# A change to a kernel

A Trainium2 kernel in raw Bass. Each change is traced through the code before it is run; then its result is given, and at the end why.

## The inputs

From the reference program:

~~~python
kernel_name = 'mk_perceiver_d2_seqx_r2_5acb4f'
~~~

The reference program's inputs, by name, type and shape:

~~~text
x: float32 [32, 32, 512]
ctx_1024: float32 [32, 257, 512]
L0_xattn_Wq: float32 [512, 512]
L0_xattn_bq: float32 [512]
L0_xattn_Wk: float32 [512, 512]
L0_xattn_bk: float32 [512]
L0_xattn_Wv: float32 [512, 512]
L0_xattn_bv: float32 [512]
L0_xattn_Wo: float32 [512, 512]
L0_xattn_bo: float32 [512]
L0_attn_Wq: float32 [512, 512]
L0_attn_Wk: float32 [512, 512]
L0_attn_Wv: float32 [512, 512]
L0_attn_gate_w: float32 [512, 512]
L0_attn_gate_b: float32 [512]
L0_attn_p_w: float32 [512, 512]
L0_attn_p_b: float32 [512]
L0_attn_out_w: float32 [512, 512]
L0_attn_out_b: float32 [512]
L0_attn_clock_w: float32 [512, 16]
L0_attn_clock_b: float32 [16]
L0_attn_ln1_g: float32 [512]
L0_attn_ln1_b: float32 [512]
L0_attn_ln2_g: float32 [512]
L0_attn_ln2_b: float32 [512]
L0_attn_mlp_w1: float32 [512, 2048]
L0_attn_mlp_b1: float32 [2048]
L0_attn_mlp_w2: float32 [2048, 512]
L0_attn_mlp_b2: float32 [512]
L0_ffn_Wg: float32 [512, 2048]
L0_ffn_bg: float32 [2048]
L0_ffn_Wu: float32 [512, 2048]
L0_ffn_bu: float32 [2048]
L0_ffn_Wd: float32 [2048, 512]
L0_ffn_bd: float32 [512]
L0_ffn_Wq: float32 [512, 512]
L0_ffn_keys: float32 [4, 64, 2, 64]
L0_ffn_down_embed: float32 [2048, 512]
L0_ffn_up_embed: float32 [2048, 512]
L1_xattn_ln_g: float32 [512]
L1_xattn_ln_b: float32 [512]
L1_xattn_Wq: float32 [512, 1024]
L1_xattn_Wkv: float32 [512, 2048]
L1_xattn_Wm: float32 [512, 1024]
L1_xattn_Wo: float32 [1024, 512]
L1_xattn_bo: float32 [512]
L1_attn_A: float32 [128]
L1_attn_Wb: float32 [512, 128]
L1_attn_bb: float32 [128]
L1_attn_Wc: float32 [128, 512]
L1_attn_bc: float32 [512]
L1_attn_Wd: float32 [512, 512]
L1_attn_bd: float32 [512]
L1_attn_Wdelta: float32 [512, 128]
L1_attn_bdelta: float32 [128]
L1_ffn_fast_b: float32 [16, 16]
L1_ffn_w_fc: float32 [2048, 512]
L1_ffn_w_proj: float32 [512, 2048]
L1_ffn_u: float32 [2048, 16]
L1_ffn_v: float32 [16, 512]
L1_ffn_gate: float32 []
~~~

## The kernel

This version passes the check below. Parts that the changes do not touch are left out, as marked.

~~~python
import numpy as np
import concourse.bass as bass
from concourse import mybir
from contextlib import ExitStack
B, L, D = 32, 32, 512
N = B * L
M = 257
KT_ = D // 128
TT = N // 128
C2 = N // 512
F = 2048
NQ = F // 512
TOPK = int(2 * np.log(L))
NKEYS, NEXP, PH = 64, 2048, 4
# ... lines 15 to 19 left out
PAIRS = B // 2
GROUPS = [(w, half) for w in ("dk", "dv", "dq") for half in range(2)]
# ... lines 22 to 58 left out
TABLE_AT, at = {}, 0
# ... lines 60 to 68 left out
COLUMN_AT, at = {}, 0
# ... lines 70 to 73 left out
def perceiver(nc, dram, out):
# ... lines 75 to 80 left out
    with ctx:
        def sb(name, shape, dt=f32):
            return ctx.enter_context(nc.sbuf_tensor(name, shape, dt))
        def sem(name):
            return ctx.enter_context(nc.semaphore(name))
        consts = sb("consts", [128, TABLE_COLS])
        cols = sb("cols", [128, COLUMN_COLS])
        def tab(name, rows=128):
            a, n = TABLE_AT[name]
            return consts[0:rows, a:a + n]
        def col(name, i=0, rows=128):
            a = COLUMN_AT[name] + i
            return cols[0:rows, a:a + 1]
        XT = sb("XT", [128, 4, N])
        small = sb("small", [128, 64])
        moments = sb("moments", [128, 96])
        scales = sb("scales", [128, 80])
# ... lines 98 to 103 stand in the diff
                return until_last.enter_context(nc.sbuf_tensor(name, shape, f32))
            Y = shared("Y", [128, 4, N])
            XN = shared("XN", [128, 4, N])
            H = shared("H", [128, 2, 4, N])
            arena = shared("arena", [128, 6, 4, 512])
            RN = 18048
            R = shared("R", [128, RN])
        def over(n):
            until_last.enter_context(nc.sbuf_tensor(f"skip{len(skips)}", [128, n], f32))
            skips.append(n)
        skips = []
        with ExitStack() as until_last:
            def part(name, shape):
                return until_last.enter_context(nc.sbuf_tensor(name, shape, f32r))
            y_low = part("y_low", [128, 4, N])
            y_high = part("y_high", [128, 4, N])
# ... lines 120 to 124 left out
        with ExitStack() as until_last:
            def shared_r(name, shape):
                return until_last.enter_context(nc.sbuf_tensor(name, shape, f32r))
# ... lines 128 to 148 left out
        with ExitStack() as until_last:
            def rounded_part(name, shape):
                return until_last.enter_context(nc.sbuf_tensor(name, shape, f32r))
# ... lines 152 to 159 left out
        with ExitStack() as until_last:
            def small_ints(name, shape):
                return until_last.enter_context(nc.sbuf_tensor(name, shape, mybir.dt.bfloat16))
# ... lines 163 to 167 left out
        with ExitStack() as until_last:
            over(28672 + 4608)
            count_tab = small_ints("count_tab", [128, TT, NQ * 4 * PH * 2])
            over(1024)
            rank_tab = small_ints("rank_tab", [128, TT, PH * NKEYS * 2])
# ... lines 173 to 177 left out
        def region(spec, base=R, limit=RN):
            got, at = {}, 0
            for name, shape in spec:
                n = int(np.prod(shape))
                ap = base[:, at:at + n]
                if len(shape) == 2:
                    ap = ap.rearrange("p (a b) -> p a b", a=shape[0])
                elif len(shape) == 3:
                    ap = ap.rearrange("p (a b c) -> p a b c", a=shape[0], b=shape[1])
                got[name] = ap
                at += n
            assert at <= limit, (at, limit)
            return got
        banks = [ctx.enter_context(nc.psum_tensor(f"bank{i}", [128, 512], f32)) for i in range(8)]
        act_bank_full, act_bank_free = sem("act_bank_full"), sem("act_bank_free")
        dve_bank_full, dve_bank_free = sem("dve_bank_full"), sem("dve_bank_free")
# ... lines 194 to 199 left out
        act_step, dve_step, pool_step = sem("act_step"), sem("dve_step"), sem("pool_step")
        in_consts, in_xT, in_xtm, in_ctx32 = sem("in_consts"), sem("in_xT"), sem("in_xtm"), sem("in_ctx32")
        in_small = sem("in_small")
        xn_tile = sem("xn_tile")
        a_std, a_var = sem("a_std"), sem("a_var")
        cx_ready, top_ready, topexp_ready = sem("cx_ready"), sem("top_ready"), sem("topexp_ready")
        w_ready, w_stored, m_loaded, mt_ready, m_zero = (sem("w_ready"), sem("w_stored"), sem("m_loaded"),
                                                         sem("mt_ready"), sem("m_zero"))
        n_var, n_std = sem("n_var"), sem("n_std")
# ... lines 209 to 215 stand in the diff
            "e_a", "e_sp", "e_cum", "e_exp", "e_hh", "e_wd", "e_wdb", "f_abs", "f_rs", "f_round", "f_tern",
            "f_vhi", "f_vlo", "f_yhi", "f_hi", "f_q", "f_lo", "f_zhi", "n_plain")}
        class Units:
            def __init__(self, banks):
                self.banks, self.at, self.n = banks, {}, 0
            def new(self, key):
                assert key not in self.at, key
                self.at[key] = self.n
                self.n += 1
                return self.n - 1
        UA, UV = Units(banks[0:4]), Units(banks[4:8])
        loads, slot_of, load_no, uses = [], {}, {}, [0] * 6
# ... lines 228 to 237 left out
        def rows4(w, r0=0, c0=0, nc_=512):
            return dram[w][r0:r0 + 512, c0:c0 + nc_].rearrange("(k p) n -> p k n", p=128)
# ... lines 240 to 284 left out
        RA = region([("m", (TT, 128)), ("mt", (TT, 128)), ("qs", (2, 512)), ("C", (1, 8)), ("cx", (8, 4)),
                     ("st", (8, 6)), ("mv", (8, 2)), ("cr", (1, 32)), ("v8", (1, 8)), ("i8", (1, 8)), ("e8", (1, 8)),
                     ("fi8", (1, 8)),
                     ("eq", (6, 32)), ("w2", (2, 32)), ("bias", (2, 512))])
        xtm, ctm = XN[:, :, :].rearrange("p a b -> p (a b)").rearrange("p (t d) -> p t d", t=8), \
            Y[:, :, :].rearrange("p a b -> p (a b)").rearrange("p (t d) -> p t d", t=8)
        ctxT32 = Y
        VA = H[:, 0].rearrange("p a b -> p (a b)").rearrange("p (t d) -> p t d", t=8)
        first_keys = R[:, 16896:17408]
        def first_high_of(i):
            return first_high[:, i] if i < 2 else late_high[:, i - 2]
        NS = region([("st", (TT, 6)), ("mv", (TT, 2)), ("std", (1, TT)), ("std1", (1, TT)), ("ratio", (1, TT)), ("warm", (1, 1))],
# ... lines 297 to 309 stand in the diff
        RD = region([("tail", (8, 128)), ("vtail", (1, 1024)), ("pt", (4, 512))], base=R2, limit=4096)
        RD["vt"] = Y[:, :, :]
        kts = [R[:, 5152 * i:5152 * i + 5152].rearrange("p (o i m) -> p o i m", o=8, i=2) for i in range(2)]
        last_rows = R[:, 9248:10272]
        RDm = region([("m256", (8, 32))], base=R[:, 14400:15592], limit=1192)
        RDa = region([("p", (4, 612)), ("kv", (2, 8, 64))], base=arena[:, 2:4, :, :].rearrange("p s a b -> p (s a b)"), limit=4096)
        XNf = XN[:, :, :].rearrange("p a b -> p (a b)")
        RDx = region([("o", (8, CT)), ("q", (2, 8, 64)), ("ptail", (1, 512)), ("aot", (2, 256))], base=XNf, limit=4096)
        OUT1 = RDx["o"]
        stage_out = [R[:, 5152:5152 + 4096].rearrange("p (b o t) -> p b o t", b=PAIRS, o=4),
                     XNf.rearrange("p (b o t) -> p b o t", b=PAIRS, o=4)]
        norms = H[:, 0, 2, 0:128]
        gate_buf, p_buf = [H[:, 1, 0, :], H[:, 1, 3, :]], [H[:, 1, 1, :], RB["p2"][:, 0, :]]
        first_out = [RB["lg"][:, 0, :], gate_buf[0], p_buf[0], H[:, 1, 2, :]]
        EE = [RC["sim"][:, 0:4].rearrange("p t n -> p (t n)"), RC["sim"][:, 4:8].rearrange("p t n -> p (t n)"),
# ... lines 325 to 374 left out
        def normed(eng, l, c):
            eng.wait_ge(act_bank_free, UA.at[("feat", l, c, 3)] + 1)
        def b1_order(j):
            return [(o, c) for c in range(C2) for o in range(4)] if j == 0 else [(o, c) for o in range(4) for c in range(C2)]
        def ch(c):
            return slice(512 * c, 512 * c + 512)
        def cs(cc):
            return slice(CT * cc, CT * cc + CT)
        def tl(t):
            return slice(128 * t, 128 * t + 128)
        block = ctx.enter_context(nc.Block())
        @block.tensor
        def _(pe):
            stage = [0]
            mm = nc.tensor.matmul
# ... lines 390 to 394 left out
            def open_act(key):
                u = UA.new(key)
                if u >= 4:
                    pe.wait_ge(act_bank_free, u - 3)
                return UA.banks[u % 4]
            def open_dve(key):
                u = UV.new(key)
                if u >= 4:
                    pe.wait_ge(dve_bank_free, u - 3)
                return UV.banks[u % 4]
            def on_act(key):
                pe.wait_ge(act_bank_free, UA.at[key] + 1)
            def on_dve(key):
                pe.wait_ge(dve_bank_free, UV.at[key] + 1)
# ... lines 409 to 414 left out
            def linear(bank, w, cols_, x, xc, more=False):
                for k in range(4):
                    last = mm(bank, w[:, k, cols_], x[:, k, xc], start=(k == 0), stop=(k == 3 and not more))
                return last
# ... lines 419 to 424 left out
            def features(l, c, key="feat"):
                if c:
                    on_dve(("lt", l, 7))
                else:
                    on_act(("lt", l, 3))
                for k in range(4):
                    b = open_act((key, l, c, k))
                    for i in range(4):
                        last = nc.tensor.transpose(b[:, tl(i)], LNS[l]["z"](4 * c + i)[:, tl(k)], tab("ident"))
                    last.then_inc(act_bank_full, 1)
# ... lines 435 to 448 left out
            for t in range(TT):
                pe.wait_ge(S["a_xn"] if t % 2 else xn_tile, t // 2 + 1)
                transformed("ldq", xtm, t)
            for t in range(TT):
# ... lines 453 to 456 left out
                for i, (name, high, low) in enumerate((("qf", lq_high, lq_low), ("kf", lk_high, lk_low))):
                    pe.wait_ge(S["a_wlo"], i + 1)
# ... lines 459 to 464 left out
            def values_of(t):
                pe.wait_ge(S["a_clo"], t // 4 + 1)
                b = open_act(("av", t))
                three(b[:, :], (lambda k: ctx_high[:, k, tl(t)], lambda k: first_high_of(2)[:, k, :]),
                      (lambda k: y_low[:, k, tl(t)], lambda k: first_low[:, 2, k, :])).then_inc(act_bank_full, 1)
            pe.wait_ge(S["a_wlo"], 3)
# ... lines 471 to 529 left out
            def rotations(o):
                for i, w in enumerate(("bq", "bk")):
                    for c in range(C2):
                        on_act((w, o, c))
                        b = open_dve(("r" + w, o, c))
                        mm(b[:, :], tab("rot"), H[:, 0, i, ch(c)], start=True, stop=True).then_inc(dve_bank_full, 1)
# ... lines 536 to 556 left out
            def gate_unit(o, c):
                b = open_dve(("bg", o, c))
                linear(b[:, :], W("bg"), tl(o), XN, ch(c)).then_inc(dve_bank_full, 1)
# ... lines 560 to 672 left out
            def split_linear(b, name, o, high, low, c, new=False):
                n = piece_no[(name, o)]
                pe.wait_ge(S["w_low"], n + 1)
                for k in range(4):
                    if new:
                        pe.wait_ge(S["x_low"], 4 * c + k + 1)
                    wh, wl = piece_high[:, n % PIECES, k, :], piece_low[:, n % PIECES, k, :]
                    for i, (w_, x_) in enumerate(((wh, high), (wh, low), (wl, high))):
                        last = mm(b[:, :], w_, x_[:, k, ch(c)], start=(k == 0 and i == 0), stop=(k == 3 and i == 2))
                return last
            def down(name, j, ready, first, then=None):
                for c in range(C2):
                    pe.wait_ge(ready, first + 8 * j + (4 * c + 4 if (name, j) == ("b2", 0) else 7 + c))
                    for o in range(4):
                        b = open_dve((name, j, c, o))
                        split_linear(b, (name, j), o, hid_high, hid_low, c).then_inc(dve_bank_full, 1)
                        if c == C2 - 1:
                            piece_used[piece_no[((name, j), o)]] = (dve_bank_full, UV.n)
# ... lines 691 to 702 stand in the diff
            features(2, 0)
# ... lines 704 to 725 stand in the diff
                        b = open_act(("cg", j, o, c))
                        split_linear(b, ("cg", j), o, y_high, y_low, c).then_inc(act_bank_full, 1)
                        b = open_dve(("cu", j, o, c))
                        split_linear(b, ("cu", j), o, y_high, y_low, c).then_inc(dve_bank_full, 1)
                    piece_used[piece_no[(("cg", j), o)]] = (act_bank_full, UA.n)
                    piece_used[piece_no[(("cu", j), o)]] = (dve_bank_full, UV.n)
                down("cd", j, S["h_low"], 32)
            released["pieces"] = (dve_bank_full, UV.n)
            pe.wait_ge(S["c_y"], 4 * C2)
            STEPS, LEAD, LAG = TT * NQ, 3, 5
            def factors_in(n):
# ... lines 737 to 740 left out
                linear(b[:, :], W(("ce", j)), tl(t % 4), Y, ch(t // 4)).then_inc(act_bank_full, 1)
                if t == TT - 1:
                    free_after_act(("ce", j))
            def factor_rows(n):
                j, t = n // TT, n % TT
                pe.wait_ge(S["c_p"], n + 1)
# ... lines 747 to 750 left out
            def factors_out(n):
# ... lines 752 to 763 left out
                else:
                    linear(b[:, :], W(("cf", j)), tl(t % 4), SJ[j % 3], ch(t // 4)).then_inc(dve_bank_full, 1)
# ... lines 766 to 898 left out
            for pr in range(PAIRS):
                b0, b1 = 2 * pr, 2 * pr + 1
# ... lines 901 to 974 left out
            four = [(i, c) for i in range(2) for c in range(C2)]
# ... lines 976 to 1058 left out
        def _(act):
            end_stage, step = common(act, act_step)
            fn = nc.scalar.activation
            def unit(key):
                u = UA.at[key]
                act.wait_ge(act_bank_full, u + 1)
                return UA.banks[u % 4]
            def copy_out(dst, src):
                fn(dst, src, ACT.Copy).then_inc(act_bank_free, 1)
# ... lines 1068 to 1082 left out
            def features(l, c, dst=None, key="feat"):
                spec = LNS[l]
                for k in range(4):
                    b = unit((key, l, c, k))
                    x = (spec["dst"] if dst is None else dst)[:, k, ch(c)]
                    if spec["g"] and dst is None:
                        fn(x, b[:, :], ACT.Identity, scale=col(spec["g"], k), bias=col(spec["b"], k)).then_inc(act_bank_free, 1)
                    else:
                        copy_out(x, b[:, :])
# ... lines 1092 to 1098 left out
            def first_weight_high(i):
                name = ("aq", "ak", "av", "ao")[i]
                act.wait_ge(slot_full[slot_of[name]], 16 * load_no[name])
                fn(first_high_of(i), W(name), ACT.Copy).then_inc(S["a_whi"], 1)
# ... lines 1103 to 1110 left out
            for t in range(TT):
                b = transformed("ldk", t)
                fn(lk_high[:, :, tl(t)], b[:, :].rearrange("p (k n) -> p k n", k=4), ACT.Copy).then_inc(S["a_khi"], 1)
            act.wait_ge(a_var, 1)
            fn(small[:, 0:8], RA["mv"][:, :, 1], ACT.Sqrt, bias=tab("eps")).then_inc(a_std, 1)
            act.wait_ge(S["a_nm"], 1)
            for t in range(1, TT, 2):
                fn(xtm[:, t, :], xtm[:, t, :], ACT.Identity, scale=small[:, t:t + 1], bias=small[:, 8 + t:9 + t]).then_inc(S["a_xn"], 1)
            first_weight_high(0)
            for t in range(TT):
                b = transformed("ldq", t)
                fn(lq_high[:, :, tl(t)], b[:, :].rearrange("p (k n) -> p k n", k=4), ACT.Copy).then_inc(S["a_qhi"], 1)
                if t == 1:
                    first_weight_high(1)
            for t in range(TT):
                act.wait_ge(act_bank_full, UA.at[("qf", t)] + 1)
                if t in (1, 2):
                    act.wait_ge(S["a_ctx"], 16)
                    fn(ctx_high[:, :, ch(t - 1)], ctxT32[:, :, ch(t - 1)], ACT.Copy).then_inc(S["a_chi"], 1)
                elif t in (3, 4):
                    first_weight_high(t - 1)
            act.wait_ge(act_bank_free, UA.at[("qf", TT - 1)] + 1)
# ... lines 1133 to 1138 left out
            for c in range(C2):
                for k in range(4):
                    fn(lk_high[:, k, ch(c)], unit(("agg", c, k))[:, :], ACT.Identity, bias=col("L0_xattn_bv", k)
                       ).then_inc(S["a_ahi"], 1)
# ... lines 1143 to 1146 left out
            def gate_half(o, c):
                fn(gate_buf[o % 2][:, ch(c)], unit(("bg", o, c))[:, :], ACT.Identity, bias=col("L0_attn_gate_b", o)
                   ).then_inc(act_bank_free, 1)
            def power_half(o, c):
                b = unit(("bp", o, c))
                fn(p_buf[o % 2][:, ch(c)], b[:, :], ACT.Identity, bias=col("L0_attn_p_b", o)).then_inc(act_bank_free, 1)
            deviations(0, 1)
            for c in range(C2):
# ... lines 1155 to 1158 left out
                fn(RB["ck"][0:16, 0, ch(c)], b[0:16, :], ACT.Identity, bias=col("clock_b", 0, 16)).then_inc(act_bank_free, 1)
                gate_half(0, c)
            act.wait_ge(act_bank_free, UA.at[("clock", C2 - 1)] + 1)
# ... lines 1162 to 1166 left out
            def gates_in(o):
                if o < 2:
                    act.wait_ge(act_bank_free, UA.at[("bg", o, C2 - 1)] + 1)
# ... lines 1170 to 1177 left out
            def score_exponentials(o):
                for h in range(4):
                    b = unit(("s", o, h))
                    fn(RB["p"][:, h, :], b[:, 0:256], ACT.Exp, scale=32 ** -0.5).then_inc(act_bank_free, 1)
# ... lines 1182 to 1188 left out
            def queries_keys(o):
                for i, w in enumerate(("bq", "bk")):
                    for c in range(C2):
                        b = unit((w, o, c))
                        fn(H[:, 0, 2 + i, ch(c)], b[:, :], ACT.Square).then_inc(S["b_sq"], 1)
                        copy_out(H[:, 0, i, ch(c)], b[:, :])
            def norm_roots(o):
                fn(norms, unit(("n", o))[:, 0:128], ACT.Sqrt).then_inc(act_bank_free, 1)
# ... lines 1197 to 1236 left out
            def normed_high(c, k):
                act.wait_ge(act_bank_free, UA.at[("feat", 1, c, k)] + 1)
                fn(xn_high[:, k, ch(c)], XN[:, k, ch(c)], ACT.Copy).then_inc(S["x_high"], 1)
            def inputs(c):
                for k in range(4):
                    b = unit(("feat", 1, c, k))
                    fn(XN[:, k, ch(c)], b[:, :], ACT.Identity, scale=col(LNS[1]["g"], k), bias=col(LNS[1]["b"], k)
                       ).then_inc(act_bank_free, 1)
# ... lines 1245 to 1256 left out
            for j in range(NQ):
                for i, (o, c) in enumerate(b1_order(j)):
                    n = 8 * j + i
                    b = unit(("b1", j, o, c))
                    if n >= 2:
                        act.wait_ge(S["h_low"], n - 1)
                    fn(hid_raw[:, n % 2], b[:, :], ACT.Gelu, bias=col("L0_attn_mlp_b1", 4 * j + o)).then_inc(act_bank_free, 1)
                    act.wait_ge(act_bank_free, UA.at[("b1", j, o, c)] + 1)
                    fn(hid_high[:, o, ch(c)], hid_raw[:, n % 2], ACT.Copy).then_inc(S["h_high"], 1)
                    if n == 2:
                        inputs(1)
                        for m in range(4, PIECES):
# ... lines 1269 to 1291 stand in the diff
                    act.wait_ge(S["c_fac"], n + 1)
                if n >= 3:
                    act.wait_ge(S["c_mul"], n - 2)
                into = EE[n % 3].rearrange("p (x h y b) -> p x h y b", x=4, h=PH, b=2)
                for h in range(PH):
                    for x in range(4 if h == PH - 1 else 0, 8):
                        last = fn(into[:, x // 2, h, :, x % 2], RC["Ey"][:, t, h, :], ACT.Copy,
                                  scale=RC["Ex"][:, t, h, 8 * j + x:8 * j + x + 1])
                last.then_inc(S["c_ee"], 1)
            def exponentials_of(t):
                act.wait_ge(S["c_topin"], t + 1)
                fn(RT["rep"], RT["rep"], ACT.Exp)
                fn(RT["sd"], RT["sd"], ACT.Exp).then_inc(S["c_topexp"], 1)
            def hidden_high(u):
                j, o, c = u // 8, u // 2 % 4, u % 2
                vrow(("cu", j, o, c))
                fn(hid_high[:, o, ch(c)], RC["s"][:, u % 4, :], ACT.Copy).then_inc(S["h_high"], 1)
            for j in range(NQ):
                for o in range(4):
                    for c in range(C2):
# ... lines 1312 to 1317 left out
                        fn(RC["s"][:, u % 4, :], b[:, :], ACT.Silu, bias=col("L0_ffn_bg", 4 * j + o)
                           ).then_inc(act_bank_free, 1)
# ... lines 1320 to 1334 left out
            def hidden(j, t):
                b = unit(("ce", j, t))
                fn(SJ[j % 3][:, t % 4, ch(t // 4)], b[:, :], ACT.Silu).then_inc(act_bank_free, 1)
# ... lines 1338 to 1340 left out
            act.wait_ge(dve_bank_full, UV.at[("cd", 3, C2 - 1, 3)] + 1)
# ... lines 1342 to 1344 left out
            for n in range(4, TT * NQ):
# ... lines 1346 to 1350 left out
                elif j < NQ:
                    if j >= 3 and t == 0:
                        act.wait_ge(dve_bank_full, UV.at[("cf", j - 3, TT - 1)] + 1)
                    hidden(j, t)
            act.wait_ge(S["d_last"], 16)
            fn(last_high[:, :, :], last_raw, ACT.Copy).then_inc(S["d_lhi"], 1)
            act.wait_ge(dve_bank_full, UV.at[("cf", 1, TT - 1)] + 1)
            for h in range(2):
                act.wait_ge(slot_full[slot_of[("dm", h)]], 16 * load_no[("dm", h)])
                fn(wmh[:, h], W(("dm", h)), ACT.Copy).then_inc(S["d_whi"], 1)
# ... lines 1361 to 1363 left out
            fn(cth[:, :, :, :], ct_first, ACT.Copy).then_inc(S["d_chi"], 1)
            features(3, 0)
            end_stage()
            def split_high(pr):
                act.wait_ge(S["d_ct"], 32 * (pr + 1))
                act.wait_ge(act_bank_full, UA.at[("mem", pr - 1, OT1 - 1)] + 1)
                fn(cth[:, :, :, :], ct, ACT.Copy).then_inc(S["d_chi"], 1)
# ... lines 1371 to 1375 left out
            def d_piece_high(n):
                if n < 4 * len(GROUPS):
# ... lines 1378 to 1381 left out
                    fn(dp_high[:, n % 4], W(name)[:, :, tl(n % 4)], ACT.Copy).then_inc(S["d_phi"], 1)
            def exponentials(bb):
                for g in range(4):
# ... lines 1385 to 1387 left out
                    if bb >= 2:
                        act.wait_ge(dve_bank_full, UV.at[("ptail", bb // 2 - 1)] + 1)
                    else:
                        act.wait_ge(S["d_zero"], 2)
                    fn(RDa["p"][:, g, 320 * (bb % 2):320 * (bb % 2) + 289], b[:, 0:289], ACT.Exp, bias=small[:, 16 + x:17 + x], scale=HD1 ** -0.5,
                       accum_out=small[:, 24 + x:25 + x]).then_inc(act_bank_free, 1)
# ... lines 1394 to 1399 left out
            fn(dx_high[:, :, ch(0)], XN[:, :, ch(0)], ACT.Copy).then_inc(S["d_xhi"], 1)
# ... lines 1401 to 1403 left out
            for c, more in ((1, (7,)),):
                features(3, c)
                normed(act, 3, c)
                fn(dx_high[:, :, ch(c)], XN[:, :, ch(c)], ACT.Copy).then_inc(S["d_xhi"], 1)
# ... lines 1408 to 1426 left out
            for pr in range(PAIRS):
                b0, b1 = 2 * pr, 2 * pr + 1
# ... lines 1429 to 1445 left out
            act.wait_ge(act_bank_free, UA.at[("lt", 4, 3)] + 1)
# ... lines 1447 to 1454 left out
            for c in range(C2):
# ... lines 1456 to 1458 left out
                fn(RE["z"][:, 0, ch(c)], b[:, :], ACT.Identity, bias=col("L1_attn_bdelta")).then_inc(act_bank_free, 1)
# ... lines 1460 to 1517 left out
        def _(dve):
            end_stage, step = common(dve, dve_step)
            v = nc.vector
            def unit(key):
                u = UV.at[key]
                dve.wait_ge(dve_bank_full, u + 1)
                return UV.banks[u % 4]
            def on_act(key):
                dve.wait_ge(act_bank_free, UA.at[key] + 1)
# ... lines 1527 to 1643 left out
            dve.wait_ge(dve_bank_free, UV.at["corr"] + 1)
# ... lines 1645 to 1659 left out
            for c in range(C2):
                for k in range(4):
                    dve.wait_ge(S["a_ahi"], 4 * c + k + 1)
                    b = UA.banks[UA.at[("agg", c, k)] % 4]
                    v.scalar_tensor_tensor(lk_low[:, k, ch(c)], b[:, :], col("L0_xattn_bv", k), lk_high[:, k, ch(c)].bitcast(f32),
                                           ALU.add, ALU.subtract).then_inc(act_bank_free, 1)
# ... lines 1666 to 1679 left out
            dve.wait_ge(act_bank_full, UA.at[("feat", 0, C2 - 1, 3)] + 1)
# ... lines 1681 to 1691 left out
            def gates(o):
# ... lines 1693 to 1705 left out
                for c in range(C2):
                    b = unit(("ck", o, c))
                    v.tensor_tensor(p[:, ch(c)], b[:, :], p[:, ch(c)], ALU.mult).then_inc(dve_bank_free, 1)
                if 0 < o < 3:
                    for c in range(C2):
                        v.tensor_scalar(gate_buf[(o + 1) % 2][:, ch(c)], unit(("bg", o + 1, c))[:, :], col("L0_attn_gate_b", o + 1), None, ALU.add
                                        ).then_inc(dve_bank_free, 1)
# ... lines 1713 to 1723 left out
            def rotate(o):
                cos = tab("cos").unsqueeze(1).to_broadcast([128, B, L])
                for w, t_, x in (("bq", t0, q), ("bk", t1, k)):
                    for c in range(C2):
                        b = unit(("r" + w, o, c))
                        v.tensor_tensor(t_[:, ch(c)].rearrange("p (b l) -> p b l", **byb),
                                        b[:, :].rearrange("p (b l) -> p b l", **byb),
                                        tab("sin").unsqueeze(1).to_broadcast([128, 16, L]), ALU.mult).then_inc(dve_bank_free, 1)
# ... lines 1732 to 1744 left out
            def spread_norm(o):
                for c in range(C2):
                    for i, x in enumerate((q, k)):
                        b = unit(("n", o, i, c))
                        v.tensor_tensor(x[:, ch(c)], b[:, :], x[:, ch(c)], ALU.mult).then_inc(dve_bank_free, 1)
            def normalise(o):
                for u in range(4):
# ... lines 1752 to 1754 left out
                    v.tensor_tensor(RB["out"][:, 2 * u:2 * u + 2, :].rearrange("p t (h n) -> p (t h) n", n=32), b[:, :, 0:32],
                                    den.unsqueeze(2).to_broadcast([128, 8, 32]), ALU.mult).then_inc(dve_bank_free, 1)
# ... lines 1757 to 1776 left out
            for c in range(C2):
                for o in range(4):
# ... lines 1779 to 1781 left out
                    v.scalar_tensor_tensor(Y[:, o, ch(c)], b[:, :], col("L0_attn_out_b", o), Y[:, o, ch(c)], ALU.add, ALU.add
                                           ).then_inc(dve_bank_free, 1)
                    if (o, c) == (0, 1):
                        statistics(1, 0)
            def inputs_low(c):
                for k in range(4):
                    dve.wait_ge(S["x_high"], 4 * c + k + 1)
                    v.tensor_tensor(xn_low[:, k, ch(c)], XN[:, k, ch(c)], xn_high[:, k, ch(c)].bitcast(f32), ALU.subtract
                                    ).then_inc(S["x_low"], 1)
# ... lines 1791 to 1798 left out
            for j in range(NQ):
                for i, (o, c) in enumerate(b1_order(j)):
                    n = 8 * j + i
                    dve.wait_ge(S["h_high"], n + 1)
                    v.tensor_tensor(hid_low[:, o, ch(c)], hid_raw[:, n % 2], hid_high[:, o, ch(c)].bitcast(f32), ALU.subtract
                                    ).then_inc(S["h_low"], 1)
                    if n == 2:
                        inputs_low(1)
                        for m in range(4, PIECES):
                            split_low(m)
                    elif n in (4, 5):
                        rows = ch(n - 4)
# ... lines 1811 to 1823 stand in the diff
                on_act(("sim", t))
                for n in range(8):
                    sim = RC["sim"][:, t, 64 * n:64 * n + 64]
                    last = v.max(RT["tv"][:, n, :], sim)
                step(last)
            def route_places(t):
                for n in range(8):
                    sim = RC["sim"][:, t, 64 * n:64 * n + 64]
                    last = v.max_index(RT["ti"][:, n, :].bitcast(u32), RT["tv"][:, n, :], sim)
# ... lines 1833 to 1847 left out
            def route_chosen(t):
# ... lines 1849 to 1851 left out
                v.tensor_tensor(RT["sd"], RC["sim"][:, t, :].rearrange("p (n k) -> p n k", n=8),
                                RT["tv"][:, :, 0:1].to_broadcast([128, 8, 64]), ALU.subtract).then_inc(S["c_topin"], 1)
# ... lines 1854 to 1874 left out
            def route_factors(t):
# ... lines 1876 to 1878 left out
                dve.wait_ge(S["c_topexp"], t + 1)
# ... lines 1880 to 1889 left out
                v.tensor_tensor(RC["Ex"][:, t], RT["sd"][:, 0:4, 0:32], rz.to_broadcast([128, PH, 32]), ALU.mult
                                ).then_inc(S["c_fac"], 1)
# ... lines 1892 to 1896 left out
            def spread(j, t):
                n = TT * j + t
                if n < TT:
                    dve.wait_ge(S["c_fac"], n + 1)
                if n:
                    dve.wait_ge(S["c_p"], n)
# ... lines 1903 to 1910 left out
                dve.wait_ge(S["c_ee"], n + 1)
                v.tensor_tensor(flat, chosen[:, :], EE[n % 3], ALU.mult).then_inc(S["c_mul"], 1)
                dve.wait_ge(S["c_mul"], n + 1)
                step(v.tensor_tensor(by_head[:, :, 0:2], by_head[:, :, 0:2], by_head[:, :, 2:4], ALU.add))
                pj = RC["pj"][:, t % 2, :]
                if n >= 2:
                    dve.wait_ge(dve_bank_full, UV.at[("pt", (n - 2) // TT, (n - 2) % TT)] + 1)
# ... lines 1918 to 1921 left out
                last.then_inc(S["c_p"], 1)
            def weigh(j, t):
# ... lines 1924 to 1926 left out
                v.tensor_tensor(x, b[:, :].rearrange("p (e n) -> p e n", e=4), x, ALU.mult).then_inc(dve_bank_free, 1)
# ... lines 1928 to 1932 left out
            for j in range(NQ):
                for o in range(4):
                    for c in range(C2):
# ... lines 1936 to 1941 left out
                        v.scalar_tensor_tensor(RC["s"][:, u % 4, :], b[:, :], col("L0_ffn_bu", 4 * j + o), RC["s"][:, u % 4, :],
                                               ALU.add, ALU.mult).then_inc(dve_bank_free, 1)
# ... lines 1944 to 1966 left out
            def from_factors(n):
                j, t = n // TT, n % TT
                if n >= STEPS - 4:
                    b = unit(("cf", j, t))
                    v.tensor_tensor(XT[:, :, tl(t)], b[:, :].rearrange("p (o n) -> p o n", o=4), XT[:, :, tl(t)], ALU.add
                                    ).then_inc(dve_bank_free, 1)
                else:
                    add_to_stream(("cf", j, t), t % 4, t // 4)
            def memory_low(h):
                dve.wait_ge(S["d_whi"], h + 1)
                v.tensor_tensor(wml[:, h], W(("dm", h)), wmh[:, h].bitcast(f32), ALU.subtract).then_inc(S["d_wlo"], 1)
# ... lines 1978 to 1988 left out
            v.tensor_tensor(last_low[:, :, :], last_raw, last_high[:, :, :].bitcast(f32), ALU.subtract).then_inc(S["d_llo"], 1)
# ... lines 1990 to 2051 left out
            for pr in range(PAIRS):
                b0, b1 = 2 * pr, 2 * pr + 1
# ... lines 2054 to 2122 left out
            for c in range(C2):
                b = unit(("bb", c))
                v.scalar_tensor_tensor(bbar[:, ch(c)], b[:, :], col("L1_attn_bb"), dl[:, ch(c)], ALU.add, ALU.mult
                                       ).then_inc(dve_bank_free, 1)
# ... lines 2127 to 2133 left out
            dve.wait_ge(dve_bank_free, UV.at[("bb", C2 - 1)] + 1)
# ... lines 2135 to 2140 left out
            v.tensor_tensor(v_parts[:, 1], vT, v_parts[:, 0].bitcast(f32), ALU.subtract).then_inc(S["f_vlo"], 1)
# ... lines 2142 to 2149 left out
            def inputs_low(c):
                if c:
                    on_act(("ff", 0, 0, 2))
                for k in range(4):
                    dve.wait_ge(S["f_yhi"], 4 * c + k + 1)
                    b = UA.banks[UA.at[("feat", 5, c, k)] % 4]
                    v.tensor_tensor(Yl[:, k, ch(c)], b[:, :], Yh[:, k, ch(c)].bitcast(f32), ALU.subtract).then_inc(act_bank_free, 1)
# ... lines 2157 to 2159 left out
            def low_rank(c):
                dve.wait_ge(S["f_zhi"], c + 1)
                v.scalar_tensor_tensor(Z2[32:48, ch(c)], UA.banks[UA.at[("z2", c)] % 4][32:48, :],
                                       cols[32:48, COLUMN_AT["gate"]:COLUMN_AT["gate"] + 1], Z2[32:48, ch(c)].bitcast(f32),
                                       ALU.mult, ALU.subtract).then_inc(act_bank_free, 1)
# ... lines 2165 to 2170 left out
            def f_add(j, c):
                for o in range(4):
                    x = XT[:, o, ch(c)]
                    v.scalar_tensor_tensor(x, unit(("fp", j, c, o))[:, :], SCALE["s"][:, 0, 16 + o:17 + o], x, ALU.mult, ALU.add
                                           ).then_inc(dve_bank_free, 1)
# ... lines 2176 to 2194 left out
        def _(pool):
# ... lines 2196 to 2202 left out
            pool.wait_ge(dve_bank_full, UV.at[("cu", NQ - 1, 3, C2 - 1)] + 1)
            pool.wait_ge(S["h_low"], 32 + 8 * NQ)
            for c in range(C2):
                for k in range(4):
                    g.tensor_tensor(Y[:, k, ch(c)], y_high[:, k, ch(c)].bitcast(f32), y_low[:, k, ch(c)].bitcast(f32), ALU.add
                                    ).then_inc(S["c_y"], 1)
# ... lines 2209 to 2213 left out
            pool.wait_ge(act_bank_free, UA.at["m256"] + 1)
            for pr in range(PAIRS):
# ... lines 2216 to 2220 left out
                if pr:
                    pool.wait_ge(dve_bank_full, UV.at[("vtail", pr - 1, 1)] + 1)
# ... lines 2223 to 2236 left out
        def _(sp):
# ... lines 2238 to 2248 left out
            sp.dma_start(ctm, dram["ctx32"]).then_inc(in_ctx32, 16)
            sp.dma_start(consts[:, :], dram["tables"]).then_inc(in_consts, 16)
            sp.dma_start(cols[:, :], dram["columns"]).then_inc(in_consts, 16)
            sp.dma_start(xtm, dram["x_tokens"]).then_inc(in_xtm, 16)
            for i in range(2):
                sp.dma_start(RA["bias"][:, i, :], dram["first_bias"][i:i + 1, :].to_broadcast([128, D])).then_inc(in_small, 16)
            load(0)
            load(1)
            sp.wait_ge(dve_bank_full, UV.at[("ldk", TT - 1)] + 1)
            sp.wait_ge(act_bank_full, UA.at[("ldk", TT - 2)] + 1)
            sp.dma_start(ctxT32[:, :, :], dram["ctx32T"]).then_inc(S["a_ctx"], 16)
            load(2)
            load(3)
            sp.dma_start(XT[:, :, :], dram["xT"].rearrange("(k p) n -> p k n", p=128)).then_inc(in_xT, 16)
# ... lines 2263 to 2272 left out
            load(6)
            load(7)
            sp.wait_ge(act_bank_full, UA.at[("av", TT - 1)] + 1)
            load(5)
            load(8)
            load(4)
            sp.dma_start(RB["cw"], dram["L0_attn_clock_w"].rearrange("(k p) n -> p k n", p=128)).then_inc(in_small, 16)
            sp.wait_ge(stage_done, 4)
# ... lines 2281 to 2292 stand in the diff
                    slot_last.update({s_: "pieces" for s_ in range(2, 6)})
                load(i)
            two = dram["ctxT"].rearrange("(k p) (b m) -> p k b m", p=128, m=M)
            def load_ct(pr, dst):
                for i in range(2):
                    sp.dma_start(dst[:, :, i, :], two[:, :, 2 * pr + i, 0:256]).then_inc(S["d_ct"], 16)
            spill = dram["spill"]
            def load_pair(pr):
# ... lines 2301 to 2318 left out
            for g_, name in enumerate(GROUPS):
                load(at_ + g_)
                w, half = name
                sp.wait_ge(act_bank_free, UA.at[(w, half, 3, C2 - 1)] + 1)
# ... lines 2323 to 2349 left out
            sp.wait_ge(dve_bank_full, UV.at[("mem", PAIRS - 1, 3)] + 1)
            sp.dma_start(e_delta_b, dram["L1_delta_b"].rearrange("(k p) n -> p k n", p=128)).then_inc(S["e_wdb"], 16)
            load_block(1)
            sp.dma_start(e_d, rows4("L1_attn_Wd")).then_inc(S["e_wd"], 16)
# ... lines 2354 to 2357 left out
            sp.dma_start(u_raw[0:LR, :], dram["uT"]).then_inc(in_small, 16)
            sp.dma_start(RE["wc"][:, 0, :], dram["L1_attn_Wc"]).then_inc(in_small, 16)
            sp.dma_start(vT, dram["vT"].rearrange("(k p) n -> p k n", p=128)).then_inc(in_small, 16)
            sp.dma_start(FB, dram["fast_bT"]).then_inc(in_small, 16)
            for n in (3, 5, 6):
                load_block(n)
            rows_out = out.rearrange("(k p) n -> p k n", p=128)
            for c in range(C2):
                for o in range(4):
                    sp.wait_ge(dve_bank_free, UV.at[("fp", NQ - 1, c, o)] + 1)
                    sp.dma_start(rows_out[:, o, ch(c)], XT[:, o, ch(c)]).then_inc(out_stored, 16)
# ... lines 2369 to 2375 stand in the diff
    got = {k: a[k] for k in _PLAIN}
    x = a["x"].reshape(N, D)
    got["x_tokens"] = np.ascontiguousarray(x.reshape(TT, 128, D).transpose(1, 0, 2))
    got["xT"] = np.ascontiguousarray(x.T)
    heads = a["ctx_1024"][:, 0:L, :].reshape(N, D)
    got["ctx32"] = np.ascontiguousarray(heads.reshape(TT, 128, D).transpose(1, 0, 2))
    got["ctx32T"] = np.ascontiguousarray(heads.T.reshape(4, 128, N).transpose(1, 0, 2))
    got["ctxT"] = np.ascontiguousarray(a["ctx_1024"].reshape(B * M, D).T)
    got["ctx_lastT"] = np.ascontiguousarray(a["ctx_1024"][:, M - 1, :].T)
    got["tables"] = np.concatenate([TABLES[k] for k in TABLES], axis=1)
    columns = np.zeros((128, COLUMN_COLS), np.float32)
    for name, n in COLUMNS:
# ... lines 2388 to 2392 left out
        else:
            columns[:, at_:at_ + n] = a[name].reshape(n, 128).T
    got["columns"] = columns
    got["first_bias"] = np.zeros((2, D), np.float32)
    for i, name in enumerate(("L0_xattn_bq", "L0_xattn_bk")):
        got["first_bias"][i] = a[name]
    keys = a["L0_ffn_keys"]
    kb = np.zeros((128, 4, 128), np.float32)
    for part in range(2):
        for h in range(4):
# ... lines 2403 to 2408 stand in the diff
    got["up_rows"] = np.ascontiguousarray(paired(a["L0_ffn_up_embed"]))
    got["L1_delta_b"] = np.ascontiguousarray(np.concatenate([a["L1_attn_Wdelta"], a["L1_attn_Wb"]], axis=1))
    got["w_fcT"] = np.ascontiguousarray(a["L1_ffn_w_fc"].T)
    got["w_projT"] = np.ascontiguousarray(a["L1_ffn_w_proj"].T)
    got["w_fc"], got["w_proj"] = a["L1_ffn_w_fc"], a["L1_ffn_w_proj"]
    got["vT"] = np.ascontiguousarray(a["L1_ffn_v"].T)
    got["fast_bT"] = np.zeros((16, 80), np.float32)
    got["uT"] = np.zeros((80, F), np.float32)
    for i in range(3):
        got["fast_bT"][:, 32 * i:32 * i + 16] = a["L1_ffn_fast_b"].T
        got["uT"][32 * i:32 * i + 16] = a["L1_ffn_u"].T
    return got
# ... lines 2421 to 2427 stand in the diff
    dram["scratch"] = nc.dram_tensor("scratch", (32, 2048), f32).ap()
    dram["spill"] = nc.dram_tensor("spill", (len(GROUPS), PAIRS, 128, 256), f32).ap()
    out = nc.dram_tensor("out_xT", (D, N), f32, kind="ExternalOutput").ap()
    perceiver(nc, dram, out)
    r = _run(nc, [{f"in_{k}": v for k, v in arrays.items()}], core_ids=[0])
    return np.ascontiguousarray(r.results[0]["out_xT"].T).reshape(B, L, D)
~~~

## The check

Each version is built for the chip and then run in the instruction-level simulator with its race detector on. The run must end, and the outputs must be finite and agree with the reference within bounds. A version can fail by a data race, a semaphore race, a deadlock, NaN or inf, wrong values, a read of memory that it has not written, or a refusal by the build. The simulator fills memory that was never written with NaN and refuses most reads of bytes that still belong to an earlier tile.

## Change 1, to the kernel above

~~~diff
--- before.py
+++ after.py
@@ -98,6 +98,7 @@
         f32r = mybir.dt.float32r
         last_high, last_low = sb("last_high", [128, 4, 32], f32r), sb("last_low", [128, 4, 32], f32r)
         last_raw = tab("rot").rearrange("p (k b) -> p k b", k=4)
+        sim_high, sim_low = sb("sim_high", [128, 4, 512], f32r), sb("sim_low", [128, 4, 512], f32r)
         PIECES = 8
         with ExitStack() as until_last:
             def shared(name, shape):
@@ -209,7 +210,7 @@
         out_stored = sem("out_stored")
         S = {n: sem(n) for n in (
             "b_ckln", "b_clock", "b_gsp", "b_gcs", "b_gcp", "b_pdif", "b_pexp", "b_sq", "b_rn", "b_cos",
-            "a_khi", "a_qhi", "a_whi", "a_wlo", "a_chi", "a_clo", "a_nm", "a_xn", "a_ahi", "a_ctx", "c_topin", "c_topexp", "c_p", "c_kb", "c_fac", "c_ee", "c_mul", "c_y", "c_wq",
+            "a_khi", "a_qhi", "a_whi", "a_wlo", "a_chi", "a_clo", "a_nm", "a_xn", "a_ahi", "a_ctx", "c_topin", "c_topexp", "c_p", "c_kb", "c_fac", "c_ee", "c_mul", "c_y", "c_wq", "c_simw",
             "w_high", "w_low", "x_high", "x_low", "h_high", "h_low",
             "d_self", "d_zero", "d_max", "d_ct", "d_chi", "d_clo", "d_whi", "d_wlo", "d_last",
             "d_lhi", "d_llo", "d_xhi", "d_xlo", "d_phi", "d_plo", "d_kv",
@@ -297,13 +298,14 @@
                     base=moments, limit=96)
         RB = region([("v", (8, 16, 33)), ("ot", (4, N)), ("reset", (1, N)), ("ck", (1, N)), ("p", (4, 256)), ("p2", (1, N)),
                      ("out", (8, 128)), ("rg", (1, N)), ("cw", (4, 16)), ("t", (2, N)), ("pm", (1, 32)), ("lg", (1, N))])
-        RC = region([("sim", (8, 512)), ("kb", (4, 128)), ("count_tab", (8, 64)), ("Ex", (8, PH, 32)), ("rank_tab", (8, 256)),
+        RC = region([("sim", (8, 512)), ("spare", (4, 128)), ("count_tab", (8, 64)), ("Ex", (8, PH, 32)), ("rank_tab", (8, 256)),
                      ("Ey", (8, PH, 64)), ("eq", (1, 2048)), ("s", (4, 512)), ("xv", (1, 8)),
                      ("pj", (2, 512)), ("tv", (8, 8)), ("ti", (8, 8)), ("cand", (PH, 64)), ("rep", (PH, 64)),
                      ("t8", (PH, 8)), ("na", (PH, 8)), ("z", (1, 4)), ("rz", (1, 4)), ("ge", (PH, 8)), ("rs", (PH, 8)),
                      ("sd", (8, 64)), ("sel", (PH, 64)), ("chosen", (1, 1024))])
         RT = RC
         CWQ = XN[:, 2:4].rearrange("p a b -> p (a b)").rearrange("p (k n) -> p k n", k=4)
+        key_blocks = R[:, 17408:17408 + 512].rearrange("p (j n) -> p j n", j=4)
         hid_raw = R[:, 16384:16384 + 1024].rearrange("p (i n) -> p i n", i=2)
         SJ = [H[:, 0], H[:, 1], XN]
         R2 = R[:, 10304:14400]
@@ -691,12 +693,22 @@
                             if then is not None and o == 1:
                                 on_dve((name, j, 0, 3))
                                 token_rows(then, 0)
+            def key_weights(k):
+                if k == 0:
+                    pe.wait_ge(S["c_wq"], 16)
+                    pe.wait_ge(S["c_kb"], 16)
+                b = open_act(("simw", k))
+                for i in range(4):
+                    last = mm(b[:, tl(i)], CWQ[:, i, tl(k)], key_blocks[:, i, :], start=True, stop=True)
+                last.then_inc(act_bank_full, 1)
             for j in range(NQ):
                 for o, c in b1_order(j):
                     b = open_act(("b1", j, o, c))
                     split_linear(b, ("b1", j), o, xn_high, xn_low, c, (j, o) == (0, 0)).then_inc(act_bank_full, 1)
                     if c == C2 - 1:
                         piece_used[piece_no[(("b1", j), o)]] = (act_bank_full, UA.n)
+                        if j == 1:
+                            key_weights(o)
                     if j == 0 and o == 2 and c == 0:
                         features(1, 1)
                 down("b2", j, S["h_low"], 0, 2 if j == NQ - 1 else None)
@@ -704,22 +716,18 @@
             on_dve(("b2", NQ - 1, 1, 3))
             token_rows(2, 1)
             end_stage()
-            pe.wait_ge(S["c_wq"], 16)
             for c in range(C2):
-                normed(pe, 2, c)
-                for o in range(4):
-                    if (o, c) == (3, 0):
-                        features(2, 1)
-                    b = open_act(("cq", o, c))
-                    linear(b[:, :], CWQ, tl(o), Y, ch(c)).then_inc(act_bank_full, 1)
-            on_act(("cq", 3, C2 - 1))
-            pe.wait_ge(S["c_kb"], 16)
-            for t in range(TT):
-                b = open_act(("sim", t))
-                for j in range(4):
-                    last = mm(b[:, tl(j)], H[:, 0, j, tl(t)], RC["kb"][:, j, :], start=True, stop=True)
-                last.then_inc(act_bank_full, 1)
-            pe.wait_ge(S["x_low"], 5 * C2)
+                if c:
+                    features(2, 1)
+                four = [open_act(("sim", 4 * c + i)) for i in range(4)]
+                for k in range(4):
+                    on_act(("feat", 2, c, k))
+                    for i in range(4):
+                        t = 4 * c + i
+                        for n, (y_, w_) in enumerate(((y_high, sim_high), (y_low, sim_high), (y_high, sim_low))):
+                            last = mm(four[i][:, :], y_[:, k, tl(t)], w_[:, k, :], start=(k == 0 and n == 0), stop=(k == 3 and n == 2))
+                        if k == 3:
+                            last.then_inc(act_bank_full, 1)
             for j in range(NQ):
                 for o in range(4):
                     for c in range(C2):
@@ -1269,23 +1277,24 @@
                             split_high(m)
                     if c == C2 - 1:
                         split_high(piece_no[(("b1", j), o)] + PIECES)
+                        if j == 1:
+                            fn(sim_high[:, o, :], unit(("simw", o))[:, :], ACT.Copy).then_inc(S["c_simw"], 1)
                 for o in range(4):
                     if j == NQ - 1 and o == 2:
                         warm()
                         deviations(2, 0)
                     split_high(piece_no[(("b2", j), o)] + PIECES)
-            features(2, 0)
+            def features_high(c):
+                for k in range(4):
+                    fn(y_high[:, k, ch(c)], unit(("feat", 2, c, k))[:, :], ACT.Copy).then_inc(S["x_high"], 1)
+            features_high(0)
             end_stage()
             deviations(2, 1)
             for c in range(C2):
-                for o in range(4):
-                    if (o, c) == (3, 0):
-                        features(2, 1)
-                    copy_out(H[:, 0, o, ch(c)], unit(("cq", o, c))[:, :])
-            for c in range(C2):
-                fn(y_high[:, :, ch(c)], Y[:, :, ch(c)], ACT.Copy).then_inc(S["x_high"], 1)
-            for t in range(TT):
-                copy_out(RC["sim"][:, t, :], unit(("sim", t))[:, :])
+                if c:
+                    features_high(1)
+                for t in range(4 * c, 4 * c + 4):
+                    copy_out(RC["sim"][:, t, :], unit(("sim", t))[:, :])
             def products(n):
                 j, t = n // TT, n % TT
                 if n < TT:
@@ -1811,13 +1820,20 @@
                         step(v.tensor_tensor(XT[:, :, rows], XT[:, :, rows], Y[:, :, rows], ALU.add))
                     if c == C2 - 1:
                         split_low(piece_no[(("b1", j), o)] + PIECES)
+                        if j == 1:
+                            dve.wait_ge(S["c_simw"], o + 1)
+                            v.tensor_tensor(sim_low[:, o, :], UA.banks[UA.at[("simw", o)] % 4][:, :], sim_high[:, o, :].bitcast(f32),
+                                            ALU.subtract).then_inc(act_bank_free, 1)
                 down("b2", "L0_attn_mlp_b2", j, 2 if j == NQ - 1 else None)
+            def features_low(c):
+                for k in range(4):
+                    dve.wait_ge(S["x_high"], 4 * C2 + 4 * c + k + 1)
+                    v.tensor_tensor(y_low[:, k, ch(c)], UA.banks[UA.at[("feat", 2, c, k)] % 4][:, :],
+                                    y_high[:, k, ch(c)].bitcast(f32), ALU.subtract).then_inc(act_bank_free, 1)
+            features_low(0)
             end_stage()
             second_half(2)
-            for c in range(C2):
-                dve.wait_ge(S["x_high"], 4 * C2 + c + 1)
-                v.tensor_tensor(y_low[:, :, ch(c)], Y[:, :, ch(c)], y_high[:, :, ch(c)].bitcast(f32), ALU.subtract
-                                ).then_inc(S["x_low"], 1)
+            features_low(1)
             v.tensor_copy(iota8, tab("iota").unsqueeze(2).to_broadcast([128, 64, 8]))
             step(v.tensor_copy(rank8[:, 0, :], tab("rank")))
             def route_maxima(t):
@@ -2281,12 +2297,13 @@
             first_split = [i for i, l_ in enumerate(loads) if l_[0] == ("cg", 0)][0]
             for i in range(9, first_split):
                 load(i)
-            sp.wait_ge(S["x_low"], 4 * C2)
-            sp.dma_start(CWQ, rows4("L0_ffn_Wq")).then_inc(S["c_wq"], 16)
+                if loads[i][0] == ("b1", 1):
+                    sp.wait_ge(S["x_low"], 4 * C2)
+                    sp.dma_start(CWQ, rows4("wqT")).then_inc(S["c_wq"], 16)
+                    sp.dma_start(key_blocks, dram["key_blocks"]).then_inc(S["c_kb"], 16)
             load(first_split)
             load(first_split + 1)
             sp.wait_ge(stage_done, 4 * 3)
-            sp.dma_start(RC["kb"], dram["key_blocks"]).then_inc(S["c_kb"], 16)
             sp.dma_start(last_raw, dram["ctx_lastT"].rearrange("(k p) b -> p k b", p=128)).then_inc(S["d_last"], 16)
             for i in range(first_split + 2, D_FIRST):
                 if loads[i][0] == ("ce", 2):
@@ -2369,7 +2386,7 @@
             sp.wait_ge(out_stored, 16 * 4 * C2)
 _PLAIN = ["L0_xattn_Wq", "L0_xattn_Wk", "L0_xattn_Wv", "L0_xattn_Wo", "L0_attn_Wq", "L0_attn_Wk", "L0_attn_Wv",
           "L0_attn_gate_w", "L0_attn_p_w", "L0_attn_out_w", "L0_attn_clock_w", "L0_attn_mlp_w1", "L0_attn_mlp_w2",
-          "L0_ffn_Wg", "L0_ffn_Wu", "L0_ffn_Wd", "L0_ffn_Wq", "L1_xattn_Wq", "L1_xattn_Wkv",
+          "L0_ffn_Wg", "L0_ffn_Wu", "L0_ffn_Wd", "L1_xattn_Wq", "L1_xattn_Wkv",
           "L1_xattn_Wm", "L1_xattn_Wo", "L1_attn_Wc", "L1_attn_Wd"]
 def layouts(inputs):
     a = {k: np.ascontiguousarray(v) for k, v in inputs.items()}
@@ -2403,6 +2420,7 @@
             o = 64 * (h % 2)
             kb[o:o + 64, 2 * part + h // 2, o:o + 64] = keys[h, :, part, :].T
     got["key_blocks"] = kb
+    got["wqT"] = np.ascontiguousarray(a["L0_ffn_Wq"].T)
     def paired(rows):
         return rows.reshape(NEXP // 128, 2, NKEYS, D).transpose(0, 2, 1, 3).reshape(NEXP, D)
     got["downT"] = np.ascontiguousarray(paired(a["L0_ffn_down_embed"]).T)
@@ -2421,7 +2439,7 @@
 def kernel(**inputs):
     import concourse.bacc as _bacc
     from concourse.bass_utils import run_bass_kernel_spmd as _run
-    nc = _bacc.Bacc("TRN2", target_bir_lowering=False, num_devices=1)
+    nc = _bacc.Bacc("TRN2", target_bir_lowering=False, num_devices=1, dynamic_dma_scratch_size=1024)
     arrays = layouts(inputs)
     f32 = mybir.dt.float32
     dram = {k: nc.dram_tensor(f"in_{k}", v.shape, f32, kind="ExternalInput").ap() for k, v in arrays.items()}
~~~

### Trace

1. The hunks in order.
 - SBUF gains `sim_high` and `sim_low`, [128,4,512] f32r each.
 - Semaphore `c_simw` is added.
 - `RC["kb"]` becomes `spare`; `key_blocks` is `R[:, 17408:17920]`.
 - PE: `key_weights(k)` adds units `("simw", k)` on the UA banks, inside `b1` at j = 1. The `cq` units go, and `sim` is built in four banks from `y_high`/`y_low` and `sim_high`/`sim_low`.
 - ACT: copies `simw` to `sim_high`; `features_high` writes `y_high`; the `cq` copies go.
 - DVE: `sim_low` and `features_low` read PSUM and increment `act_bank_free`.
 - SP: `CWQ` and `key_blocks` load after the `("b1", 1)` load.
 - Host: `wqT` is added, `L0_ffn_Wq` dropped, and `dynamic_dma_scratch_size=1024` set.

2. Space. The new tiles take 2 × 4 × 512 × 4 = 16384 bytes per partition. The Trainium skill's SBUF page gives 224 KiB with 16 KiB for descriptor scratch. If the argument means bytes per partition, it returns 15360 bytes, so net growth is 1024. The known tiles sum to 16384 (XT) + 960 + 1024 + 186880 (shared) = 205248, then 221632 with the new ones. That leaves 6720 of 228352 for `consts` and `cols`, whose widths are in left-out lines. The total cannot be formed; some risk stays.

3. Does `key_blocks` collide? `hid_raw` ends at 17408, where `key_blocks` begins. `RB["lg"]` spans 16608 to 17632 and is stage-b data; `hid_raw` already reuses its bytes by then. `RC["chosen"]` is 16912 to 17936, written only in routing, after the stage boundary. RN is 18048. No overlap in time appears.

4. Does `CWQ` land on live data? `CWQ` is `XN[:, 2:4]`. SP waits `S["x_low"]` 4*C2 = 8, which DVE reaches only after reading all of XN, each read after the ACT copy it follows through `x_high`. `wqT` supplies rows d in tile i, so `CWQ[:, i, tl(k)]` as lhsT times block i gives rows of Wq times the keys. PE waits `c_wq` and `c_kb` at k = 0, before the first read. Each of the four matmuls has start=True on disjoint columns with no later accumulation, so cleared bits do no harm. `x_low` needs only the j = 0 loads, so SP does not wait in a circle.

5. `y_low` and `y_high` are the first parts of the second stack, so they take the bytes of Y and XN. `features_high(0)` writes XN bytes after the last `simw` read, which ACT has seen through `act_bank_full`. Old order wrote Y and then split it; now the split comes from PSUM. Pool still rebuilds Y from the halves. The place of `LNS[2]["z"]` and any gain are in left-out lines, so nothing is concluded from them.

6. The sim banks. After `feat(2,0,0..3)` come four `sim` units. Opening them needs those `feat` banks freed by DVE, after ACT's `x_high`: 4*C2+4*c+k+1 = 9 to 12 for c = 0, matching 8 earlier increments. For c = 1, ACT copies `sim` 0..3 before `features_high(1)`, so DVE's frees follow ACT's. Then `on_act(("feat", 2, c, k))` covers both halves before PE reads them, replacing the removed `x_low` wait. No deadlock and no miscounting here.

7. Who frees `simw`, and does the count keep unit order? `act_bank_free` is a plain count, and `open_act` for unit u waits u-3, which is meant to prove unit u-4 is free. That holds only if frees come in unit order. Let `simw(0)` be unit s. Then `b1(1,1,0)` is s+1, `b1(1,1,1)` s+2, `simw(1)` s+3, `b1(1,2,0)` s+4. Units s+1 and s+2 are freed by ACT's Gelu; unit s by DVE's `sim_low` instruction.

8. Can ACT free s+1 before DVE frees s? After the `c_simw` copy ACT takes n = 8+2 = 10: `unit` waits `act_bank_full` for s+1, then `act.wait_ge(S["h_low"], n - 1)` = 9. DVE reaches `h_low` 9 at n = 8, that is (o,c) = (0,0). DVE's `sim_low` for o = 0 comes after n = 9's `hid_low` and `split_low`. So the wait does not cover it, and Gelu may increment first.

9. Does PE's wait then err? Opening s+4 waits `act_bank_free` at s+1. The count before either is s. Either ACT's Gelu on s+1 or DVE's read of s can bring it to s+1. In the first case PE starts `b1(1,2,0)` in bank s%4 while DVE may still read `simw(0)` there. Could another PE wait order it? Unit s+3 waits for count s only. `split_linear` waits `w_low` for a piece split eight pieces earlier. The DVE banks are not opened until `down`. None orders it. For o = 1 the same holds, with s+4 = `b1(1,3,0)`. For o = 2 and 3 the reuse falls after or across `down`, whose `open_dve` waits on DVE frees issued after `sim_low`.

10. How likely is the bad order in time? PE must finish twelve 512-column matmuls for s+1 before Gelu starts, during which DVE probably finishes. So values probably come out right on the simulated schedule. The hazard lies in the semaphore: two increments from two engines, unordered, either of which meets one wait. Elsewhere the code orders such a change of freeing engine, as with `act.wait_ge(act_bank_free, UA.at[("qf", TT - 1)] + 1)`.

11. Weighing. The mathematics, bank counts of `sim`, and data placement close where printed. The SBUF total stays open by a small margin. The unordered frees of `simw` and the next `b1` unit exist on every schedule, and the detector is expected to report them as a semaphore race before any PSUM overlap shows itself.

Verdict before the run: it fails with a semaphore race (chance of passing: 27 in 100).

### Result

The version failed with a semaphore race.

~~~text
SemaphoreRace: PE (I-2832) waits for semaphore $101 act_bank_free >= 149, which can be met by DVE (I-16989) (incremented it to 149) and also by Activation (I-13371) (incremented it to 150): on hardware the wait may pass after either.
~~~

## Trying a fix

Steps 7 to 9 found this fault. PE's `act_bank_free` >= 149 can be met by DVE's free of `simw` (count 149) or by Activation's Gelu free (count 150). ACT must await DVE's free before its next Gelu; waiting right after the `sim_high` copy covers all four `o`.

~~~diff
--- before.py
+++ after.py
@@ -1280,4 +1280,5 @@
                         if j == 1:
                             fn(sim_high[:, o, :], unit(("simw", o))[:, :], ACT.Copy).then_inc(S["c_simw"], 1)
+                            act.wait_ge(act_bank_free, UA.at[("simw", o)] + 1)
                 for o in range(4):
                     if j == NQ - 1 and o == 2:
~~~

Each later Gelu free now follows the DVE free, so the counts come in unit order. DVE's `sim_low` needs only `h_high`, the split pieces and `c_simw`, all issued by ACT before the new wait, so no circle is seen. The `feat` and `sim` frees alternate between engines too, but `on_act` and ACT's program order separate them. Remaining risk: the left-out place of `LNS[2]["z"]`, the overlay of `y_high` and `y_low`, and the SBUF total. Chance of passing: 77 in 100.

The patched version passed the check.

The pass confirms the message gone and no deadlock on the simulated schedule; the patched version was not run on a chip. The patch cures the fault, giving up overlap of ACT's next Gelu with `sim_low` and, at `o` = 3, of the `b2` `split_high` calls. "needs only" is false: DVE must first finish `down("b2", "L0_attn_mlp_b2", j, ...)` for j = 0, fed by PE. The same wait could also stand just before ACT's next Gelu, which would still order that free after DVE's.

## Why change 1 failed

`act_bank_free` is a bare count, and `open_act` infers from it that one particular unit is free, so, where no other wait orders the bank's reuse, frees must come in unit order. An increment that a wait does not count, but that could meet it in place of a counted one, is safe only when ordered after the wait or after the increments counted. The rule comes from the message and the code. Before the change, ACT freed every `b1` unit, and its queue kept the order.

A chip could be harmed: PE could write the bank while DVE reads it, which the Trainium skill's PSUM page gives as `PSUM_COLLISION` with wrong data. That was not run on a chip; in the simulated run DVE's increment came first.

The trace in hindsight. The forecast before the first run was right, and steps 7 to 9 decided it. Step 4 is false in "`wqT` supplies rows d in tile i": `wqT` is `L0_ffn_Wq` transposed, so tile i holds query dimensions and `tl(k)` selects d; the product it names is still right. The sums recount: 186880, 221632, 6720 left, `h_low` 9, twelve matmuls. The race message settles step 2's space doubt, since the build went through, and the patched version adds no tile. Step 2 rested on left-out widths and a guessed unit of the scratch argument; step 10's timing was a guess that the message's DVE-first order fits.

To carry over. When a bank in a ring guarded by one counting semaphore gets a different freeing engine, check that the next unit's free, on the other engine, is ordered after it or after the wait that counts it; otherwise a wait for the count does not say which bank is free.
